# A change to a kernel

A Trainium2 kernel in raw Bass. Each change is traced through the code before it is run; then its result is given, and at the end why.

## The inputs

The reference program's inputs, by name, type and shape:

~~~text
L0_attn_x: float32 [2, 1024, 512]
L0_attn_Wq: float32 [512, 512]
L0_attn_Wk: float32 [512, 512]
L0_attn_Wv: float32 [512, 512]
L0_attn_Wg: float32 [512, 512]
L0_attn_Wo: float32 [512, 512]
L0_attn_gamma: float32 [512]
L0_attn_beta: float32 [512]
L0_ffn_base_w: float32 [512, 512]
L0_ffn_base_b: float32 [512]
L0_ffn_router_w: float32 [8, 512]
L0_ffn_router_b: float32 [8]
L0_ffn_lora_A: float32 [8, 512, 16]
L0_ffn_lora_B: float32 [8, 16, 512]
L1_attn_Wq: float32 [512, 512]
L1_attn_Wk: float32 [512, 512]
L1_attn_Wv: float32 [512, 512]
L1_attn_Wo: float32 [512, 512]
L1_attn_Wbeta: float32 [512, 16]
L1_attn_ln_w: float32 [16, 32]
L1_attn_ln_b: float32 [16, 32]
L1_attn_Wg1: float32 [512, 32]
L1_attn_Wg2: float32 [32, 512]
L1_attn_norm_w: float32 [512]
L1_ffn_gate_weight: float32 [16, 512]
L1_ffn_e_score_correction_bias: float32 [16]
L1_ffn_gate_proj: float32 [16, 352, 512]
L1_ffn_up_proj: float32 [16, 352, 512]
L1_ffn_down_proj: float32 [16, 512, 352]
L1_ffn_shared_gate_w: float32 [704, 512]
L1_ffn_shared_up_w: float32 [704, 512]
L1_ffn_shared_down_w: float32 [512, 704]
~~~

## The kernel

This version passes the check below. Parts that the changes do not touch are left out, as marked.

~~~python
from contextlib import ExitStack
import numpy as np
import concourse.bass as bass
from concourse import mybir
ALU = mybir.AluOpType
ACT = mybir.ActivationFunctionType
F32 = mybir.dt.float32
F32R = mybir.dt.float32r
U32 = mybir.dt.uint32
AX = mybir.AxisListType.X
P = 128
B, L, D, H = 2, 1024, 512, 16
DH = D // H
KC = D // P
NT = L // P
HG = P // DH
# ... lines 17 to 20 left out
TTT = 16
NCH = P // TTT
MOE_E, MOE_I, MOE_G, TOP = 16, 352, 4, 6
NS = 2
SLOTS = 2 * P
FULL = (B * L * TOP + MOE_E * (SLOTS - 1)) // SLOTS
PAIRS = (FULL + 2) // 2
TILES = 2 * PAIRS + 2
# ... lines 29 to 39 left out
class Phase:
# ... lines 41 to 48 left out
    def sb(self, name, shape, dt=F32):
        return self.stack.enter_context(self.nc.sbuf_tensor(f"{self.name}_{name}", shape, dt))
# ... lines 51 to 63 left out
        last = pe.matmul(out, hi(c), wlo(c), start=False, stop=stop and c == n - 1, skip_group_check=True)
# ... lines 65 to 100 left out
        self.eps = eps
# ... lines 102 to 138 left out
        self.nc, self.eps = nc, eps
# ... lines 140 to 160 left out
def gated_recurrence(nc, K, bank, a):
# ... lines 162 to 168 left out
    ph = Phase(nc, "gla")
# ... lines 170 to 197 left out
    with nc.Block() as block:
# ... lines 199 to 237 left out
        def _(pool):
# ... lines 239 to 249 left out
            def states(n):
                b, first = n % 2, (NSUB + 1) * n
                def scaled(out, in_, c):
# ... lines 253 to 561 left out
def lora_and_projections(nc, K, bank, a):
# ... lines 563 to 570 left out
    ph = Phase(nc, "ffn")
# ... lines 572 to 583 left out
    q3, kn, sq, sg = ph.sb2("q3", [P, D]), ph.sb2("kn", [P, D]), ph.sb2("sq", [P, D]), ph.sb2("sg", [P, D])
    qe, one = ph.sb2("qe", [P, D]), ph.sb("one", [P, 1])
    kw = ph.sb2("kw", [P, 6, H])
    te = ph.sb2("te", [P, HG, KC, DH + 1])
# ... lines 588 to 590 left out
    kk, own = ph.sb2("kk", [P, D]), ph.sb("own", [P, HG])
# ... lines 592 to 607 left out
    consts = ph.counter("consts", 16 * 8)
    ones_made = ph.counter("ones", 1)
    with nc.Block() as block:
# ... lines 611 to 626 left out
                sp.wait_ge(s["kk"][b].sem, s["kk"][b].now(i))
# ... lines 628 to 632 left out
                sp.dma_start(rows("te", i, b), te[b][:].rearrange("p j g d -> p (j g d)")).then_inc(s["stored"][b].sem, 16)
# ... lines 634 to 647 left out
        def _(pool):
# ... lines 649 to 663 left out
                pool.wait_ge(s["te"][b].sem, s["te"][b].now(i))
# ... lines 665 to 668 left out
            def centred(b, i):
                pool.wait_ge(s["tm"][b].sem, s["tm"][b].now(i))
                body = te[b][:, :, :, 0:DH]
                nc.gpsimd.tensor_tensor(body, body, tm[b][:].unsqueeze(3).to_broadcast([P, HG, KC, DH]), ALU.subtract).then_inc(s["tc"][b].sem, 1)
# ... lines 673 to 686 left out
        def _(act):
            act.wait_ge(consts.sem, consts.now(1))
            act.wait_ge(ones_made.sem, ones_made.now(1))
            nc.scalar.preload_act_table_set("natural_log_exp_and_others")
            def lead_x1(b, i):
                act.wait_ge(s["x1T"][b].sem, s["x1T"][b].now(i))
                act.wait_ge(s["q"][b].sem, s["q"][b].last(i))
                nc.scalar.copy(xh[b][:].rearrange("p c t -> p (c t)"), bk[b][3][:]).then_inc(s["x1h"][b].sem, 1)
            def soft(b, i):
                act.wait_ge(s["neg"][b].sem, s["neg"][b].now(i))
                nc.scalar.activation(ex[b][:], lg[b][:], ACT.Exp, bias=neg[b][:, 0:1]).then_inc(s["ex"][b].sem, 1)
            def lead_mid(b, i):
                act.wait_ge(s["midT"][b].sem, s["midT"][b].now(i))
                nc.scalar.copy(mh[b][:], bk[b][3][:, 0:P]).then_inc(s["mh"][b].sem, 1)
            def lead_x2(b, i):
                act.wait_ge(s["x2T"][b].sem, s["x2T"][b].now(i))
                nc.scalar.copy(xh[b][:].rearrange("p c t -> p (c t)"), bk[b][0][:]).then_inc(s["x2h"][b].sem, 1)
            def keys_squared(b, i):
                act.wait_ge(s["bg"][b].sem, s["bg"][b].now(i))
                nc.scalar.copy(g1[b][:], bk[b][1][:, H:H + DH]).then_inc(s["g1"][b].sem, 1)
                act.wait_ge(s["k"][b].sem, s["k"][b].now(i))
                nc.scalar.activation(sq[b][:], bk[b][3][:], ACT.Square).then_inc(s["sq"][b].sem, 1)
            def keys_root(b, i):
# ... lines 710 to 712 left out
                nc.scalar.activation(kw[b][:, 2], kw[b][:, 1], ACT.Exp, scale=-0.5).then_inc(s["kn3"][b].sem, 1)
            def sigmoid(b, i, dst, src, e, log, made):
                nc.scalar.activation(dst[:], src, ACT.Exp, scale=-1.0).then_inc(s[e][b].sem, 1)
                act.wait_ge(s[e][b].sem, s[e][b].now(i))
                nc.scalar.activation(dst[:], dst[:], ACT.Ln, bias=one[:, 0:1]).then_inc(s[log][b].sem, 1)
                act.wait_ge(s[log][b].sem, s[log][b].now(i))
                nc.scalar.activation(dst[:], dst[:], ACT.Exp, scale=-1.0).then_inc(s[made][b].sem, 1)
            def gate_inputs(b, i):
                nc.scalar.activation(kw[b][:, 5], bk[b][1][:, 0:H], ACT.Exp, scale=-1.0).then_inc(s["eta_e"][b].sem, 1)
# ... lines 722 to 724 left out
            def turned(b, i, more):
                act.wait_ge(s["g1Tp"][b].sem, s["g1Tp"][b].now(i))
                nc.scalar.copy(g1T[b][:], bk[b][3][0:DH, 0:P]).then_inc(s["g1T"][b].sem, 1)
# ... lines 728 to 730 left out
                nc.scalar.copy(kk[b][:].rearrange("p (j g d) -> p g j d", j=HG, d=DH), by_chunk(kn[b][:])).then_inc(s["kk"][b].sem, 1)
# ... lines 732 to 738 left out
            def half(front, back, more=True):
                if back:
                    lead_x2(*back)
                if front:
                    soft(*front)
                if back:
                    keys_squared(*back)
                if front:
                    lead_mid(*front)
                if back:
                    keys_root(*back)
                    gate_inputs(*back)
                if front:
                    nx[front[0]].guesses(nc, act, front[1])
                if back:
                    turned(*back, more)
# ... lines 755 to 763 left out
        def _(dve):
            dve.wait_ge(consts.sem, consts.now(1))
            def trail_x1(b, i):
                dve.wait_ge(s["x1h"][b].sem, s["x1h"][b].now(i))
                nc.vector.tensor_tensor(xl[b][:].rearrange("p c t -> p (c t)"), bk[b][3][:],
                                        xh[b][:].bitcast(F32).rearrange("p c t -> p (c t)"), ALU.subtract).then_inc(s["x1l"][b].sem, 1)
# ... lines 770 to 772 left out
            def route(b, i):
# ... lines 774 to 787 left out
                nc.vector.tensor_tensor(mid[b][:].rearrange("p (e r) -> p e r", e=EXPERTS),
                                        bk[b][1][:, 0:P].rearrange("p (e r) -> p e r", e=EXPERTS),
                                        ex[b][:].unsqueeze(2).to_broadcast([P, EXPERTS, RANK]), ALU.mult).then_inc(s["mid"][b].sem, 1)
            def trail_mid(b, i):
                dve.wait_ge(s["mh"][b].sem, s["mh"][b].now(i))
                nc.vector.tensor_tensor(ml[b][:], bk[b][3][:, 0:P], mh[b][:].bitcast(F32), ALU.subtract).then_inc(s["ml"][b].sem, 1)
# ... lines 794 to 802 left out
            def trail_x2(b, i):
                dve.wait_ge(s["x2h"][b].sem, s["x2h"][b].now(i))
                nc.vector.tensor_tensor(xl[b][:].rearrange("p c t -> p (c t)"), bk[b][0][:],
                                        xh[b][:].bitcast(F32).rearrange("p c t -> p (c t)"), ALU.subtract).then_inc(s["x2l"][b].sem, 1)
            def keys(b, i):
                dve.wait_ge(s["sq"][b].sem, s["sq"][b].now(i))
                step("ss", b, i, nc.vector.tensor_reduce(kw[b][:, 0], heads_of(sq[b][:]), AX, ALU.add))
                nc.vector.tensor_scalar(kw[b][:, 0], kw[b][:, 0], 1e-6, None, ALU.add).then_inc(s["kn1"][b].sem, 1)
                dve.wait_ge(s["kn3"][b].sem, s["kn3"][b].now(i))
                step("kn4", b, i, nc.vector.tensor_tensor(kw[b][:, 3], kw[b][:, 2], kw[b][:, 2], ALU.mult))
                step("m1b", b, i, nc.vector.tensor_tensor(kw[b][:, 3], kw[b][:, 3], kw[b][:, 0], ALU.mult))
                step("m2b", b, i, nc.vector.tensor_scalar(kw[b][:, 3], kw[b][:, 3], -0.5, 1.5, ALU.mult, ALU.add))
                step("kr", b, i, nc.vector.tensor_tensor(kw[b][:, 4], kw[b][:, 3], kw[b][:, 2], ALU.mult))
                dve.wait_ge(s["kk"][b].sem, s["kk"][b].last(i))
                step("kn", b, i, nc.vector.tensor_tensor(heads_of(kn[b][:]), heads_of(bk[b][3][:]),
                                                      kw[b][:, 4].unsqueeze(2).to_broadcast([P, H, DH]), ALU.mult))
# ... lines 819 to 825 left out
            def targets(b, i):
                dve.wait_ge(s["kn"][b].sem, s["kn"][b].now(i))
                dve.wait_ge(s["v"][b].sem, s["v"][b].now(i))
                nc.vector.tensor_tensor(te[b][:, :, :, 0:DH].rearrange("p j g d -> p g j d"), by_chunk(bk[b][0][:]),
                                        by_chunk(kn[b][:]), ALU.subtract).then_inc(s["te"][b].sem, 1)
# ... lines 831 to 834 left out
            def half(front, back, more=True):
                if back:
                    trail_x2(*back)
                if front:
                    route(*front)
                    trail_mid(*front)
                if back:
                    keys(*back)
                if back:
                    targets(*back)
                if front:
                    norm_stats(*front)
                if back:
                    gates(*back)
                if front:
                    norm_apply(*front)
                if back:
                    means(*back)
                if back and more:
                    trail_x1(back[0], back[1] + 1)
# ... lines 855 to 863 left out
        def _(pe):
            pe.wait_ge(consts.sem, consts.now(1))
# ... lines 866 to 892 left out
            def turns(b, i, more):
# ... lines 894 to 901 left out
                pe.wait_ge(s["te"][b].sem, s["te"][b].now(i))
# ... lines 903 to 907 left out
            def half(front, back, more=True):
                if back:
                    b, i = back
                    pe.wait_ge(s["sg_e"][b].sem, s["sg_e"][b].last(i))
                    turn(b, i, x2[b], bk[b][0], "x2", "x2T")
                if front:
                    ffn(*front)
                if back:
                    projections(*back)
                if front:
                    lora_lead(*front)
                if back:
                    times(bk[back[0]][0][:], back[0], "Wv3").then_inc(s["v"][back[0]].sem, 1)
                if front:
                    lora(*front)
                if back:
                    times(bk[back[0]][2][:], back[0], "Wq3").then_inc(s["q"][back[0]].sem, 1)
                    turns(*back, more)
            turn_x1(1, 1)
            turn_x1(0, 1)
            half((1, 1), None)
            with pe.Fori(1, NT) as i:
                half((0, i), (1, i))
                half((1, i + 1), (0, i))
            half((0, NT), (1, NT), more=False)
            half(None, (0, NT), more=False)
    ph.end()
    top.close()
def ttt_recurrence(nc, K, bank, a):
# ... lines 937 to 961 stand in the diff
    def keys(n, g, b):
        f, r = place(n)
        return KQ[f][:, 0, b, r, g]
    def queries(n, g, b):
        f, r = place(n)
        return KQ[f][:, 1, b, r, g]
    def rows(name, i):
        return a[name][i * B * P:(i + 1) * B * P, :]
# ... lines 970 to 976 stand in the diff
                if i >= 2:
                    sp.wait_ge(s["QS"], ST * (i - 1))
                    sp.wait_ge(s["KK"], ST * (i - 1))
                for k, name in enumerate(("ks", "qs")):
                    for b in range(B):
                        dst = KQ[f][:, k, b].rearrange("p n g t -> p (n g t)")
                        sp.dma_start(dst, rows(name, i)[b * P:(b + 1) * P, :]).then_inc(in_KQ[f], 16)
                sp.wait_ge(cleared[f], 1)
                if i >= 2:
                    sp.wait_ge(s["u"], ST * (i - 1))
                    sp.wait_ge(s["SU"], ST * (i - 1))
                for b in range(B):
                    keys_src = a["kk"][(i * B + b) * R64:(i * B + b + 1) * R64, :].rearrange("(j t) (n d) -> j t n d", j=HG, d=DH)
                    goal_src = rows("te", i)[b * P:(b + 1) * P, :].rearrange("(n t) (j e) -> j t n e", t=TTT, j=HG)
                    for j in range(HG):
                        r = slice(b * R64 + j * TTT, b * R64 + (j + 1) * TTT)
                        sp.dma_start(te[f][r].rearrange("t n g e -> t n (g e)"), goal_src[j]).then_inc(in_te[f], 16)
                        sp.dma_start(kk[f][r, :, :, j].rearrange("t n g d -> t (n g) d"), keys_src[j]).then_inc(in_te[f], 16)
            def store(i):
                sp.wait_ge(s["qh"], ST * (i + 1))
                for b in range(B):
                    dst = rows("qh", i)[b * P:(b + 1) * P, :].rearrange("(n t) (j e) -> j t n e", t=TTT, j=HG)
                    for j in range(HG):
                        r = slice(b * R64 + j * TTT, b * R64 + (j + 1) * TTT)
                        sp.dma_start(dst[j], qh[i % 2][r].rearrange("t n g e -> t n (g e)")).then_inc(qh_out[i % 2], 16)
            load(0)
            load(1)
            for i in range(NI):
                store(i)
                if i + 2 < NI:
                    load(i + 2)
            for f in range(2):
                sp.wait_ge(qh_out[f], 16 * 8 * NI // 2)
        @block.gpsimd
        def _(pool):
# ... lines 1012 to 1035 stand in the diff
            for n in range(STEPS):
                f, r = place(n)
# ... lines 1038 to 1044 stand in the diff
                if r == 0 and n >= 2 * ST:
                    act.wait_ge(qh_out[f], 16 * 8 * (n // (2 * ST)))
                nc.scalar.copy(qh[f][:, r].rearrange("p g e -> p (g e)"), bQ[:, 0:P]).then_inc(s["qh"], 1)
# ... lines 1048 to 1054 stand in the diff
                return t.unsqueeze(2).to_broadcast([P, G, DH])
# ... lines 1056 to 1101 stand in the diff
                return slice(b * R64, (b + 1) * R64)
# ... lines 1103 to 1121 stand in the diff
                keys_times(bA, n, lambda g, b: queries(n, g, b), "A")
                if n + 1 < STEPS:
                    if place(n + 1)[1] == 0:
# ... lines 1125 to 1135 stand in the diff
                pe.wait_ge(s["S"], n + 1)
                if n + 1 < STEPS:
                    keys_times_state(n + 1).then_inc(s["KS"], 1)
                if n:
                    pe.wait_ge(s["qh"], n)
                queries_times_state(n)
                pe.wait_ge(s["u"], n + 1)
# ... lines 1143 to 1161 stand in the diff
                    prepare(n + 1)
    nc.clear_and_free_semaphores([*s.values(), *cleared, *in_KQ, *in_te, *qh_out])
    ph.end()
def attention_output(nc, K, bank, a):
    top = ExitStack()
    wh = top.enter_context(nc.sbuf_tensor("out_w_hi", [P, KC, D], F32R))
    wl = top.enter_context(nc.sbuf_tensor("out_w_lo", [P, KC, D], F32R))
    load_split(nc, "out_w", [(a["Wo3"], wh[:].rearrange("p c n -> p (c n)"), wl[:].rearrange("p c n -> p (c n)"))])
    ph = Phase(nc, "out")
    bk = [bank[0:4], bank[4:8]]
    ident = ph.sb("ident", [P, P])
    w_all, b_all, norm_w = ph.sb("w_all", [P, D]), ph.sb("b_all", [P, D]), ph.sb("norm_w", [P, KC])
    eps6, eps5 = ph.sb("eps6", [P, 1]), ph.sb("eps5", [P, 1])
    names = ["qh", "q3", "sg", "x2"]
    t = {n: ph.sb2(n, [P, D]) for n in names}
    xc, sq, og, oT, r, x3T = (ph.sb2(n, [P, D]) for n in ("xc", "sq", "og", "oT", "r", "x3T"))
    wg, qg = ph.sb2("wg", [P, D]), ph.sb2("qg", [P, D])
# ... lines 1179 to 1182 left out
    for n, per in [("in", 16 * 3), ("x2_in", 16), ("s1", 1), ("xc", 1), ("sq", 1), ("s2", 1), ("sd", 1), ("rs", 1), ("hat", 1), ("ow", 1), ("wg", 1),
# ... lines 1184 to 1186 left out
    consts = ph.counter("consts", 16 * 4)
    epsed = ph.counter("eps", 2)
    def rows(name, i, b):
        return a[name][bass.ds((i * 2 + (b - 2)) * P, P), :]
    def by_place(v):
        return v.rearrange("p (g j e) -> p j g e", g=KC, j=HG)
    def placed(v):
        return v.rearrange("p (j g e) -> p j g e", g=KC, j=HG)
    def each_head(v):
        return v.unsqueeze(2).to_broadcast([P, H, DH])
    with nc.Block() as block:
        @block.sync
        def _(sp):
            for dst, src in ((ident, K["ident"]), (w_all, a["w_all"]), (b_all, a["b_all"]), (norm_w, a["norm_w"])):
                sp.dma_start(dst[:], src).then_inc(consts.sem, 16)
# ... lines 1202 to 1226 left out
        def _(pool):
# ... lines 1228 to 1230 left out
            pool.wait_ge(consts.sem, consts.now(1))
# ... lines 1232 to 1246 left out
        def _(act):
            act.wait_ge(consts.sem, consts.now(1))
            act.wait_ge(epsed.sem, epsed.now(1))
            def square(b, i, src, got, made):
                act.wait_ge(s[got][b].sem, s[got][b].now(i))
                nc.scalar.activation(sq[b][:], src[b][:], ACT.Square).then_inc(s[made][b].sem, 1)
            def root(b, i, col, got, made):
                act.wait_ge(s[got][b].sem, s[got][b].now(i))
                nc.scalar.activation(w[b][:, col + 1], w[b][:, col], ACT.Sqrt, scale=1.0 / DH, bias=eps6[:, 0:1]).then_inc(s[made][b].sem, 1)
            def scaled(b, i):
                act.wait_ge(s["oTp"][b].sem, s["oTp"][b].now(i))
                for c in range(KC):
                    last = nc.scalar.activation(oT[b][:, c * P:(c + 1) * P], bk[b][0][:, c * P:(c + 1) * P], ACT.Identity,
                                                scale=norm_w[:, c:c + 1])
                last.then_inc(s["oT"][b].sem, 1)
            def root_x(b, i):
                act.wait_ge(s["mv"][b].sem, s["mv"][b].now(i))
                nc.scalar.activation(mv[b][:, 2:3], mv[b][:, 1:2], ACT.Sqrt, bias=eps5[:, 0:1]).then_inc(s["sd3"][b].sem, 1)
            def turned(b, i):
                act.wait_ge(s["x3Tp"][b].sem, s["x3Tp"][b].now(i))
                act.wait_ge(s["stored"][b].sem, s["stored"][b].last(i))
                nc.scalar.copy(x3T[b][:], bk[b][2][:]).then_inc(s["x3T"][b].sem, 1)
            def half(front, back):
                if back:
                    root(*back, 4, "s3", "sd2")
                    scaled(*back)
                if front:
                    square(*front, xc, "xc", "sq")
                    root(*front, 1, "s2", "sd")
                    square(*front, og, "og", "sq2")
                if back:
                    root_x(*back)
                    turned(*back)
# ... lines 1280 to 1287 left out
        def _(dve):
            dve.wait_ge(consts.sem, consts.now(1))
# ... lines 1290 to 1298 left out
            def unit(b, i):
                dve.wait_ge(s["sq"][b].sem, s["sq"][b].now(i))
                step("s2", b, i, nc.vector.tensor_reduce(w[b][:, 1], heads_of(sq[b][:]), AX, ALU.add))
                dve.wait_ge(s["sd"][b].sem, s["sd"][b].now(i))
                step("rs", b, i, nc.vector.reciprocal(w[b][:, 3], w[b][:, 2]))
                step("hat", b, i, nc.vector.tensor_tensor(heads_of(xc[b][:]), heads_of(xc[b][:]), each_head(w[b][:, 3]), ALU.mult))
# ... lines 1305 to 1315 left out
            def split(b, i):
                dve.wait_ge(s["oT"][b].sem, s["oT"][b].now(i))
                step("oh", b, i, nc.vector.tensor_copy(oh[b][:].rearrange("p c t -> p (c t)"), oT[b][:]))
                nc.vector.tensor_tensor(ol[b][:].rearrange("p c t -> p (c t)"), oT[b][:],
                                        oh[b][:].bitcast(F32).rearrange("p c t -> p (c t)"), ALU.subtract).then_inc(s["ol"][b].sem, 1)
            def norm(b, i):
# ... lines 1322 to 1330 left out
                nc.vector.tensor_scalar(r[b][:], r[b][:], mv[b][:, 0:1], mv[b][:, 3:4], ALU.subtract, ALU.mult).then_inc(s["x3"][b].sem, 1)
            def half(front, back):
                if back:
                    rms(*back)
                    split(*back)
                if front:
                    centre(*front)
                    unit(*front)
                if back:
                    norm(*back)
# ... lines 1341 to 1347 left out
        def _(pe):
            pe.wait_ge(consts.sem, consts.now(1))
# ... lines 1350 to 1366 left out
class Routing:
    def __init__(self, nc, ph, dve, bank, w6, slot6, expert_row):
        N = B * NT
        self.nc, self.dve, self.bank, self.w6, self.slot6, self.expert_row = nc, dve, bank, w6, slot6, expert_row
        self.bias = ph.sb("bias", [P, MOE_E])
# ... lines 1372 to 1376 left out
        self.c1, self.c2 = ph.sb("c1", [P, N, MOE_E, MOE_E]), ph.sb("c2", [P, N // 2, MOE_E, MOE_E])
# ... lines 1378 to 1382 left out
        self.scored, self.chain, self.chosen, self.counted, self.counts_read, self.placed = (
            nc.alloc_semaphore(name=f"route_{n}") for n in ("scored", "chain", "chosen", "counted", "counts_read", "placed"))
# ... lines 1385 to 1410 left out
    def larger(self, vals, m):
        half = B * NT // 2
# ... lines 1413 to 1456 left out
        earlier = self.view(self.c2, B * NT, MOE_E)
# ... lines 1458 to 1498 left out
def shared_experts(nc, K, bank, a, acc, w6, slot6, x_row, y_row, expert_row, xh, xl):
    N, NB = B * NT, 4
    TB = N * P // NB
    ph = Phase(nc, "moe")
    GU, DN = 2 * KC * MOE_I, 3 * D
# ... lines 1504 to 1508 left out
    before, ones = ph.sb("before", [P, P]), ph.sb("ones", [P, P])
    ident, pair, table = ph.sb("ident", [P, P]), ph.sb("pair", [P, N, TOP, 2]), ph.sb("table", [TILES, SLOTS, 2])
# ... lines 1511 to 1514 left out
    gate_in, consts, freed, lead, trail, logits_made, logits_out, logits_turned, given, listed, turned, rows_made = (
        nc.alloc_semaphore(name=f"slots_{n}") for n in
# ... lines 1517 to 1688 left out
def routed_experts(nc, K, bank, a, x_row, y_row, expert_row):
    ph = Phase(nc, "routed")
    GU, DN, NR = 2 * KC * MOE_I, 3 * D, (MOE_E + NS) * P
# ... lines 1692 to 1698 left out
    zero, ident = ph.sb("zero", [P, DN]), ph.sb("ident", [P, P])
# ... lines 1700 to 1705 left out
    asked, consts, zeroed = (nc.alloc_semaphore(name=f"routed_{n}") for n in ("asked", "consts", "zeroed"))
    with nc.Block() as block:
        @block.sync
        def _(sp):
            sp.dma_start(ident[:], K["ident"]).then_inc(consts, 16)
# ... lines 1711 to 1751 left out
        def _(act):
# ... lines 1753 to 1758 left out
            nc.scalar.copy(guh[0][:].rearrange("p a c n -> p (a c n)"), guf[0][:]).then_inc(s["guh"].sem, 1)
            act.wait_ge(s["turned"].sem, s["turned"].part(1, 1))
            turned_lead(0, s["xh"].sem)
            with act.Fori(1, PAIRS + 1) as i:
                for r in range(2):
# ... lines 1764 to 1766 left out
                    nc.scalar.copy(guh[q][:].rearrange("p a c n -> p (a c n)"), guf[q][:]).then_inc(s["guh"].sem, 1)
                    for c, (o, m) in enumerate(ICH):
# ... lines 1769 to 1771 left out
                        if c == 0:
                            act.wait_ge(dn_in[r], 16 * i)
                            act.wait_ge(s["dn"].sem, s["dn"].part(i, 2 * r))
                            nc.scalar.copy(dnh[r][:].rearrange("p c n -> p (c n)"), dnf[r][:]).then_inc(s["dnh"].sem, 1)
                        act.wait_ge(s["prod"].sem, s["prod"].part(i, 3 * r + c + 1))
                        nc.scalar.copy(ih[r][0:m, c], sil[(3 * r + c) % 2][0:m]).then_inc(s["ih"].sem, 1)
# ... lines 1778 to 1780 left out
                    for h in range(2):
                        act.wait_ge(s["dn"].sem, s["dn"].part(i, 2 * r + h + 1))
                        nc.scalar.copy(y[r][:, h], y_bank[h][:]).then_inc(s["y"].sem, 1)
        @block.vector
        def _(dve):
# ... lines 1786 to 1795 left out
            nc.vector.memset(zero[:], 0.0).then_inc(zeroed, 1)
            dve.wait_ge(zeroed, 7)
            for dst in (dnh[1], dnl[1], ih[1], il[1]):
                nc.vector.tensor_copy(dst[:].rearrange("p c n -> p (c n)"), zero[:, 0:3 * dst.shape[2]]).then_inc(zeroed, 1)
            for q in range(2):
                nc.vector.tensor_copy(y[q][:].rearrange("p h d -> p (h d)"), zero[:, 0:2 * D]).then_inc(zeroed, 1)
            dve.wait_ge(s["guh"].sem, s["guh"].part(1, 1))
            nc.vector.tensor_tensor(gul[0][:].rearrange("p a c n -> p (a c n)"), guf[0][:],
                                    guh[0][:].bitcast(F32).rearrange("p a c n -> p (a c n)"), ALU.subtract).then_inc(s["gul"].sem, 1)
            dve.wait_ge(s["xh"].sem, s["xh"].part(1, 1))
            turned_trail(0, s["xl"].sem)
            with dve.Fori(1, PAIRS + 1) as i:
                for r in range(2):
# ... lines 1809 to 1817 left out
                    nc.vector.tensor_tensor(gul[q][:].rearrange("p a c n -> p (a c n)"), guf[q][:],
                                            guh[q][:].bitcast(F32).rearrange("p a c n -> p (a c n)"), ALU.subtract).then_inc(s["gul"].sem, 1)
                    for c, (o, m) in enumerate(ICH):
# ... lines 1821 to 1823 left out
                        if c == 0:
                            dve.wait_ge(s["dnh"].sem, s["dnh"].part(i, r + 1))
                            nc.vector.tensor_tensor(dnl[r][:].rearrange("p c n -> p (c n)"), dnf[r][:],
                                                    dnh[r][:].bitcast(F32).rearrange("p c n -> p (c n)"), ALU.subtract).then_inc(s["dnl"].sem, 1)
                        dve.wait_ge(s["ih"].sem, s["ih"].part(i, 3 * r + c + 1))
                        nc.vector.tensor_tensor(il[r][0:m, c], sil[k][0:m], ih[r][0:m, c].bitcast(F32), ALU.subtract).then_inc(s["il"].sem, 1)
# ... lines 1830 to 1832 left out
        def _(pe):
# ... lines 1834 to 1839 left out
            pe.wait_ge(consts, 16)
# ... lines 1841 to 1865 left out
    nc.clear_and_free_semaphores([*x_in, *gu_in, *dn_in, *y_out, asked, consts, zeroed])
    ph.end()
def experts(nc, K, bank, a):
# ... lines 1869 to 1884 left out
    ph = Phase(nc, "last")
    y = [ph.sb(f"y{k}", [P, TOP, D]) for k in range(4)]
    st, mv, rs, eps = ph.sb("st", [P, N, 6]), ph.sb("mv", [P, N, 2]), ph.sb("rs", [P, 2, N]), ph.sb("eps", [P, 1])
    less = ph.sb("less", [P, N])
    added, stats, aggr, root, negated, centred, inv, done, stored = (
        nc.alloc_semaphore(name=f"last_{n}") for n in ("added", "stats", "aggr", "root", "negated", "centred", "inv", "done", "stored"))
    y_in = [nc.alloc_semaphore(name=f"last_y_in{k}") for k in range(4)]
    with nc.Block() as block:
# ... lines 1893 to 1900 left out
        def _(dve):
            nc.vector.memset(eps[:], 1e-5)
            def inverse(m):
                dve.wait_ge(root, 2 * m + 2)
                nc.vector.reciprocal(rs[:, 1, 2 * m:2 * m + 2], rs[:, 0, 2 * m:2 * m + 2]).then_inc(inv, 1)
# ... lines 1906 to 1923 left out
        def _(act):
            nc.scalar.preload_act_table_set("sqrt_and_others")
            def roots(m):
                for n in (2 * m, 2 * m + 1):
                    act.wait_ge(aggr, n + 1)
                    nc.scalar.activation(rs[:, 0, n:n + 1], mv[:, n, 1:2], ACT.Sqrt, bias=eps[:, 0:1]).then_inc(root, 1)
                    nc.scalar.mul(less[:, n:n + 1], mv[:, n, 0:1], -1.0).then_inc(negated, 1)
            def normed(m):
                for n in (2 * m, 2 * m + 1):
                    act.wait_ge(negated, n + 1)
                    nc.scalar.activation(acc[:, n], acc[:, n], ACT.Identity, bias=less[:, n:n + 1]).then_inc(centred, 1)
                act.wait_ge(inv, m + 1)
                for n in (2 * m, 2 * m + 1):
                    act.wait_ge(centred, n + 1)
                    nc.scalar.activation(acc[:, n], acc[:, n], ACT.Copy, scale=rs[:, 1, n:n + 1]).then_inc(done, 1)
# ... lines 1939 to 1948 left out
                pool.dma_start(a["out"][b, i * P:(i + 1) * P, :], acc[:, n]).then_inc(stored, 16)
            pool.wait_ge(stored, 16 * N)
    ph.stack.close()
    top.close()
def shape_constants():
    N = B * NT
    tok = np.arange(P)
    sub, mid = tok // SUB, (tok // SUB) * SUB + SUB // 2 - 1
    src, dst = tok[:, None], tok[None, :]
    same = sub[:, None] == sub[None, :]
    m = mid[None, :]
    cum = same * (((src > m) & (src <= dst)) * 1.0 - ((src > dst) & (src <= m)) * 1.0)
    edges = [-1, *(np.arange(NSUB) * SUB + SUB // 2 - 1), P - 1]
    sel = np.stack([(tok > lo) & (tok <= hi) for lo, hi in zip(edges[:-1], edges[1:])], 1)
    return {
        "ident": np.eye(P),
# ... lines 1965 to 1972 stand in the diff
        "order": np.broadcast_to(np.arange(EXPERTS), (P, EXPERTS)),
        "before": src < dst,
        "ones": np.ones((P, P)),
        "token": tok[:, None],
        "filled": np.broadcast_to(np.arange(B * L // SLOTS) * SLOTS, (P, B * L // SLOTS)),
        "tiles": np.broadcast_to(np.arange(TILES), (P, TILES)),
        "pair": np.stack(np.broadcast_arrays((np.arange(N)[None, :] * P + tok[:, None])[:, :, None],
                                             ((np.arange(N)[None, :] * P + tok[:, None]) * TOP)[:, :, None] + np.arange(TOP)), 3).reshape(P, -1),
        "free": np.stack(np.broadcast_arrays(0, NOWHERE + np.arange(TILES * SLOTS)), 1),
        "heads": (tok[:, None] // DH) == (tok[None, :] // DH),
    }
def by_feature(w):
    n = w.shape[0] // P
    return np.ascontiguousarray(w.reshape(n, P, -1).transpose(1, 0, 2).reshape(P, -1))
def layout(x):
    x = {k: np.asarray(v) for k, v in x.items()}
    tok = x["L0_attn_x"].reshape(B, NT, P, D).transpose(1, 0, 2, 3)
    a = {"x": tok.reshape(-1, D)}
    a["xT"] = tok.reshape(NT, B, P, KC, P).transpose(0, 1, 4, 3, 2).reshape(-1, D)
# ... lines 1992 to 1995 left out
    def on_all(v):
        return np.broadcast_to(v, (P, v.size))
    a["base"] = by_feature(x["L0_ffn_base_w"].T)
    a["base_b"], a["router_b"] = on_all(x["L0_ffn_base_b"]), on_all(x["L0_ffn_router_b"])
    ar = np.concatenate([x["L0_ffn_lora_A"].transpose(1, 0, 2).reshape(D, -1), x["L0_ffn_router_w"].T], 1)
    a["AR"] = by_feature(np.pad(ar, ((0, 0), (0, FULL_RATE - ar.shape[1]))))
# ... lines 2002 to 2005 left out
    a["BG"] = by_feature(np.concatenate([x["L1_attn_Wbeta"], x["L1_attn_Wg1"]], 1))
    a["Wg2"] = x["L1_attn_Wg2"]
    for n in ("ln_w", "ln_b"):
        v = x[f"L1_attn_{n}"].reshape(KC, HG, DH).transpose(1, 0, 2).reshape(1, HG, 1, KC * DH)
        a[n] = np.broadcast_to(v, (B, HG, TTT, KC * DH)).reshape(P, KC * DH)
    for n in ("w", "b"):
        a[n + "_all"] = on_all(x["L1_attn_ln_" + n].reshape(KC, HG, DH).transpose(1, 0, 2).reshape(-1))
# ... lines 2013 to 2024 left out
def build(nc, a, out):
# ... lines 2026 to 2029 left out
    a["kk"] = nc.dram_tensor("mid_kk", (B * NT * HG * TTT, NCH * P), F32).ap()
# ... lines 2031 to 2033 left out
    with ExitStack() as ctx:
        bank = [ctx.enter_context(nc.psum_tensor(f"bank{k}", [P, D], F32)) for k in range(8)]
# ... lines 2036 to 2050 left out
~~~

## The check

Each version is built for the chip and then run in the instruction-level simulator with its race detector on. The run must end, and the outputs must be finite and agree with the reference within bounds. A version can fail by a data race, a semaphore race, a deadlock, NaN or inf, wrong values, a read of memory that it has not written, or a refusal by the build. The simulator fills memory that was never written with NaN and refuses most reads of bytes that still belong to an earlier tile.

## Change 1, to the kernel above

~~~diff
--- before.py
+++ after.py
@@ -937,25 +937,25 @@
     ST, NI = NCH, NT
     STEPS, HALF = ST * NI, ST // 2
     ph = Phase(nc, "ttt")
-    bS, bQ, bA, bC = bank[0:4]
-    bH = bank[4:6]
+    bS, (bQ, bA, bC), bH = bank[0:2], bank[2:5], bank[5:7]
     G = KC
-    R64 = HG * TTT
-    tri, seq = ph.sb("tri", [P, R64]), ph.sb("seq", [P, 2])
+    R64, R32, NP = HG * TTT, HG * TTT // 2, 2
+    tri = ph.sb("tri", [P, R32])
     w_row, w2 = ph.sb("w_row", [P, G, DH]), ph.sb("w2", [P, G, DH])
-    zero = ph.sb("zero", [P, 2 * P])
+    zero = ph.sb("zero", [P, P])
     KQ = ph.sb2("KQ", [P, 2, B, ST, G, R64])
     kk = ph.sb2("kk", [P, ST, G, HG, DH])
     te = ph.sb2("te", [P, ST, G, DH + 1])
     qh = ph.sb2("qh", [P, ST, G, DH])
-    S = ph.sb("S", [P, G, B, DH])
-    am, cross = ph.sb("am", [P, G, R64]), ph.sb("cross", [P, G, R64])
-    u, ub = ph.sb("u", [P, G, DH]), ph.sb("ub", [P, G, B, DH])
-    c1, c2, c3, c4, c5, c6 = (ph.sb(f"c{k}", [P, G, DH]) for k in range(6))
-    eps, m, re = ph.sb("eps", [P, 1]), ph.sb("m", [P, 6, G]), ph.sb("re", [P, G])
+    S = ph.sb("S", [P, B, G, DH])
+    am, cross = ph.sb("am", [P, G, R32]), ph.sb("cross", [P, G, R32])
+    u = ph.sb("u", [P, G, DH])
+    squares, pair, scaled = (ph.sb(n, [P, 2, G, DH]) for n in ("squares", "pair", "scaled"))
+    c1, c2, c3, c4 = (ph.sb(f"c{k}", [P, G, DH]) for k in range(4))
+    eps, m, re = ph.sb("eps", [P, 1]), ph.sb("m", [P, 5, G]), ph.sb("re", [P, G])
     s = {n: nc.alloc_semaphore(name=f"ttt_{n}") for n in (
-        "consts", "zero", "eps", "w2", "s0", "S", "KH", "KS", "QS", "A", "KK", "cross", "sq", "s2", "sd", "xw", "r1", "v1", "rs", "re",
-        "t", "hat", "gw", "p", "r2", "q", "v2", "u", "ub", "am", "SU", "AU", "qh")}
+        "consts", "zero", "eps", "w2", "s0", "S", "KH", "KS", "QS", "A", "KK", "cross", "sq", "kh", "sums", "sd", "xw", "v1", "rs", "re",
+        "t", "gw", "p", "r2", "q", "v2", "u", "am", "SU", "AU", "qh")}
     cleared, in_KQ, in_te, qh_out = ([nc.alloc_semaphore(name=f"ttt_{n}{f}") for f in range(2)] for n in ("cleared", "in_KQ", "in_te", "qh_out"))
     def place(n):
         return n // ST % 2, n % ST
@@ -970,7 +970,7 @@
     with nc.Block() as block:
         @block.sync
         def _(sp):
-            for t, src in ((tri, K["tri"]), (seq, K["seq"]), (w_row, a["ln_w"])):
+            for t, src in ((tri, K["tri"]), (w_row, a["ln_w"])):
                 sp.dma_start(t[:] if len(t.shape) < 3 else t[:].rearrange("p g d -> p (g d)"), src).then_inc(s["consts"], 16)
             def load(i):
                 f = i % 2
@@ -1012,24 +1012,35 @@
             nc.gpsimd.memset(zero[:], 0.0).then_inc(s["zero"], 1)
             nc.gpsimd.memset(kk[0][:], 0.0).then_inc(cleared[0], 1)
             nc.gpsimd.memset(kk[1][:], 0.0).then_inc(cleared[1], 1)
+            for n in range(STEPS):
+                f, r = place(n)
+                pool.wait_ge(s["rs"], n + 1)
+                if r == 0:
+                    pool.wait_ge(in_te[f], 16 * 16 * (n // (2 * ST) + 1))
+                if n:
+                    pool.wait_ge(s["u"], n)
+                nc.gpsimd.tensor_tensor(re[:], m[:, 3], te[f][:, r, :, DH], ALU.mult).then_inc(s["re"], 1)
         @block.scalar
         def _(act):
             nc.scalar.preload_act_table_set("sqrt_and_others")
             def deviation(n):
                 act.wait_ge(s["KH"], n + 1)
-                if n:
-                    act.wait_ge(s["r2"], n)
-                nc.scalar.activation(c2[:].rearrange("p g e -> p (g e)"), bH[n % 2][:, 0:P], ACT.Square).then_inc(s["sq"], 1)
-                act.wait_ge(s["s2"], n + 1)
-                nc.scalar.activation(m[:, 2], m[:, 1], ACT.Sqrt, scale=1.0 / DH, bias=eps[:, 0:1]).then_inc(s["sd"], 1)
+                nc.scalar.activation(squares[:, 0].rearrange("p g e -> p (g e)"), bH[n % 2][:, 0:P], ACT.Square).then_inc(s["sq"], 1)
+                if n:
+                    act.wait_ge(s["t"], n)
+                nc.scalar.copy(pair[:, 1].rearrange("p g e -> p (g e)"), bH[n % 2][:, 0:P]).then_inc(s["kh"], 1)
+                act.wait_ge(s["sums"], n + 1)
+                nc.scalar.activation(m[:, 2], m[:, 0], ACT.Sqrt, scale=1.0 / DH, bias=eps[:, 0:1]).then_inc(s["sd"], 1)
             def state(n):
                 act.wait_ge(s["SU"], n)
                 if n:
                     act.wait_ge(s["QS"], n)
                     act.wait_ge(s["KS"], n + 1)
                 else:
-                    act.wait_ge(s["s0"], 1)
-                nc.scalar.copy(S[:].rearrange("p g b e -> p (g b e)"), bS[:, 0:2 * P]).then_inc(s["S"], 1)
+                    act.wait_ge(s["s0"], B)
+                for b in range(B):
+                    last = nc.scalar.copy(S[:, b].rearrange("p g e -> p (g e)"), bS[b][:, 0:P])
+                last.then_inc(s["S"], 1)
             state(0)
             act.wait_ge(s["eps"], 1)
             deviation(0)
@@ -1038,7 +1049,7 @@
                 if n + 1 < STEPS:
                     act.wait_ge(s["KK"], n + 1)
                     act.wait_ge(s["KH"], n + 1)
-                    nc.scalar.copy(cross[:].rearrange("p g n -> p (g n)"), bC[:, 0:G * R64]).then_inc(s["cross"], 1)
+                    nc.scalar.copy(cross[:].rearrange("p g n -> p (g n)"), bC[:, 0:G * R32]).then_inc(s["cross"], 1)
                     deviation(n + 1)
                     state(n + 1)
                 act.wait_ge(s["AU"], n + 1)
@@ -1048,7 +1059,7 @@
         @block.vector
         def _(dve):
             nc.vector.memset(eps[:], 1e-6).then_inc(s["eps"], 1)
-            dve.wait_ge(s["consts"], 16 * 3)
+            dve.wait_ge(s["consts"], 16 * 2)
             nc.vector.tensor_tensor(w2[:], w_row[:], w_row[:], ALU.mult).then_inc(s["w2"], 1)
             dve.wait_ge(s["w2"], 1)
             def over_e(t):
@@ -1056,46 +1067,42 @@
             for n in range(STEPS):
                 f, r = place(n)
                 kh = bH[n % 2][:, 0:P].rearrange("p (g e) -> p g e", g=G)
+                dve.wait_ge(s["KH"], n + 1)
+                nc.vector.tensor_tensor(squares[:, 1], kh, w2[:], ALU.mult).then_inc(s["xw"], 1)
+                dve.wait_ge(s["xw"], n + 1)
                 dve.wait_ge(s["sq"], n + 1)
-                nc.vector.tensor_reduce(m[:, 1], c2[:], AX, ALU.add).then_inc(s["s2"], 1)
-                nc.vector.tensor_tensor(c3[:], kh, w2[:], ALU.mult).then_inc(s["xw"], 1)
-                dve.wait_ge(s["xw"], n + 1)
-                nc.vector.tensor_reduce(m[:, 4], c3[:], AX, ALU.add).then_inc(s["r1"], 1)
-                dve.wait_ge(s["r1"], n + 1)
-                nc.vector.scalar_tensor_tensor(c4[:], over_e(m[:, 4]), -1.0 / DH, c3[:], ALU.mult, ALU.add).then_inc(s["v1"], 1)
+                nc.vector.tensor_reduce(m[:, 0:2].rearrange("p k g -> p (k g)"), squares[:].rearrange("p k g e -> p (k g) e"), AX, ALU.add).then_inc(s["sums"], 1)
+                dve.wait_ge(s["sums"], n + 1)
+                nc.vector.scalar_tensor_tensor(pair[:, 0], over_e(m[:, 1]), -1.0 / DH, squares[:, 1], ALU.mult, ALU.add).then_inc(s["v1"], 1)
                 dve.wait_ge(s["sd"], n + 1)
+                if n:
+                    dve.wait_ge(s["re"], n)
                 nc.vector.reciprocal(m[:, 3], m[:, 2]).then_inc(s["rs"], 1)
                 dve.wait_ge(s["v1"], n + 1)
+                dve.wait_ge(s["kh"], n + 1)
                 dve.wait_ge(s["rs"], n + 1)
-                nc.vector.tensor_tensor(c3[:], c4[:], over_e(m[:, 3]), ALU.mult).then_inc(s["t"], 1)
-                nc.vector.tensor_tensor(c1[:], kh, over_e(m[:, 3]), ALU.mult).then_inc(s["hat"], 1)
+                nc.vector.tensor_tensor(scaled[:], pair[:], m[:, 3].unsqueeze(1).unsqueeze(3).to_broadcast([P, 2, G, DH]), ALU.mult).then_inc(s["t"], 1)
                 if r == 0:
                     dve.wait_ge(in_te[f], 16 * 16 * (n // (2 * ST) + 1))
                 dve.wait_ge(s["t"], n + 1)
-                nc.vector.tensor_tensor(c3[:], c3[:], te[f][:, r, :, 0:DH], ALU.add).then_inc(s["gw"], 1)
-                nc.vector.tensor_tensor(re[:], m[:, 3], te[f][:, r, :, DH], ALU.mult).then_inc(s["re"], 1)
-                dve.wait_ge(s["hat"], n + 1)
+                nc.vector.tensor_tensor(c1[:], scaled[:, 0], te[f][:, r, :, 0:DH], ALU.add).then_inc(s["gw"], 1)
                 dve.wait_ge(s["gw"], n + 1)
-                nc.vector.tensor_tensor(c2[:], c3[:], c1[:], ALU.mult).then_inc(s["p"], 1)
+                nc.vector.tensor_tensor(c2[:], c1[:], scaled[:, 1], ALU.mult).then_inc(s["p"], 1)
                 dve.wait_ge(s["p"], n + 1)
-                nc.vector.tensor_reduce(m[:, 5], c2[:], AX, ALU.add).then_inc(s["r2"], 1)
+                nc.vector.tensor_reduce(m[:, 4], c2[:], AX, ALU.add).then_inc(s["r2"], 1)
                 dve.wait_ge(s["r2"], n + 1)
-                nc.vector.tensor_tensor(c5[:], c1[:], over_e(m[:, 5]), ALU.mult).then_inc(s["q"], 1)
+                nc.vector.tensor_tensor(c3[:], scaled[:, 1], over_e(m[:, 4]), ALU.mult).then_inc(s["q"], 1)
                 dve.wait_ge(s["q"], n + 1)
-                nc.vector.scalar_tensor_tensor(c6[:], c5[:], 1.0 / DH, c3[:], ALU.mult, ALU.subtract).then_inc(s["v2"], 1)
+                nc.vector.scalar_tensor_tensor(c4[:], c3[:], 1.0 / DH, c1[:], ALU.mult, ALU.subtract).then_inc(s["v2"], 1)
                 if n:
                     dve.wait_ge(s["SU"], n)
                     dve.wait_ge(s["AU"], n)
                 dve.wait_ge(s["re"], n + 1)
                 dve.wait_ge(s["v2"], n + 1)
-                nc.vector.tensor_tensor(u[:], c6[:], over_e(re[:]), ALU.mult).then_inc(s["u"], 1)
-                dve.wait_ge(s["u"], n + 1)
-                if n + 1 < STEPS:
-                    nc.vector.tensor_tensor(ub[:], u[:].unsqueeze(2).to_broadcast([P, G, B, DH]),
-                                            seq[:].unsqueeze(1).unsqueeze(3).to_broadcast([P, G, B, DH]), ALU.mult).then_inc(s["ub"], 1)
+                nc.vector.tensor_tensor(u[:], c4[:], over_e(re[:]), ALU.mult).then_inc(s["u"], 1)
                 dve.wait_ge(s["A"], n + 1)
-                nc.vector.tensor_tensor(am[:], bA[:, 0:G * R64].rearrange("p (g n) -> p g n", g=G),
-                                        tri[:].unsqueeze(1).to_broadcast([P, G, R64]), ALU.mult).then_inc(s["am"], 1)
+                nc.vector.tensor_tensor(am[:], bA[:, 0:G * R32].rearrange("p (g n) -> p g n", g=G),
+                                        tri[:].unsqueeze(1).to_broadcast([P, G, R32]), ALU.mult).then_inc(s["am"], 1)
         @block.tensor
         def _(pe):
             def half(b):
@@ -1103,19 +1110,24 @@
             def keys_times_state(n):
                 for g in range(G):
                     for b in range(B):
-                        last = pe.matmul(bH[n % 2][half(b), g * DH:(g + 1) * DH], keys(n, g, b), S[:, g, b, :],
+                        last = pe.matmul(bH[n % 2][half(b), g * DH:(g + 1) * DH], keys(n, g, b), S[:, b, g, :],
                                          start=(g == 0), stop=False, skip_group_check=True)
                 return last
             def queries_times_state(n):
                 for g in range(G):
                     for b in range(B):
-                        last = pe.matmul(bQ[half(b), g * DH:(g + 1) * DH], queries(n, g, b), S[:, g, b, :],
+                        last = pe.matmul(bQ[half(b), g * DH:(g + 1) * DH], queries(n, g, b), S[:, b, g, :],
                                          start=(g == 0), stop=False, skip_group_check=True)
                 last.then_inc(s["QS"], 1)
+            def quarters():
+                for b in range(B):
+                    for p in range(NP):
+                        yield b, p, slice((b * NP + p) * R32, (b * NP + p + 1) * R32)
             def keys_times(out, n, other, made):
                 for g in range(G):
-                    for b in range(B):
-                        last = pe.matmul(out[half(b), g * R64:(g + 1) * R64], keys(n, g, b), other(g, b),
+                    for b, p, q in quarters():
+                        feats, toks = slice(p * NP * DH, (p + 1) * NP * DH), slice(p * R32, (p + 1) * R32)
+                        last = pe.matmul(out[q, g * R32:(g + 1) * R32], keys(n, g, b)[feats, toks], other(g, b)[feats, toks],
                                          start=True, stop=True, skip_group_check=True)
                 last.then_inc(s[made], 1)
             def prepare(n):
@@ -1125,11 +1137,12 @@
                         pe.wait_ge(in_KQ[place(n + 1)[0]], 16 * 4 * ((n + 1) // (2 * ST) + 1))
                     keys_times(bC, n, lambda g, b: keys(n + 1, g, b), "KK")
             pe.wait_ge(s["zero"], 1)
-            pe.matmul(bS[:, 0:2 * P], zero[:, 0:P], zero[:], start=True, stop=False, skip_group_check=True).then_inc(s["s0"], 1)
+            for b in range(B):
+                pe.matmul(bS[b][:, 0:P], zero[:], zero[:], start=True, stop=False, skip_group_check=True).then_inc(s["s0"], 1)
             pe.wait_ge(in_KQ[0], 16 * 4)
             pe.wait_ge(s["S"], 1)
             keys_times_state(0).then_inc(s["KS"], 1)
-            pe.matmul(bH[0][:, 0:P], zero[:, 0:P], zero[:, 0:P], start=False, stop=True, skip_group_check=True).then_inc(s["KH"], 1)
+            pe.matmul(bH[0][:, 0:P], zero[:], zero[:], start=False, stop=True, skip_group_check=True).then_inc(s["KH"], 1)
             prepare(0)
             for n in range(STEPS):
                 f, r = place(n)
@@ -1143,19 +1156,20 @@
                 if n + 1 < STEPS:
                     pe.wait_ge(s["cross"], n + 1)
                     for g in range(G):
-                        for b in range(B):
-                            last = pe.matmul(bH[(n + 1) % 2][half(b), g * DH:(g + 1) * DH], cross[half(b), g, :], u[half(b), g, :],
+                        for b, p, q in quarters():
+                            last = pe.matmul(bH[(n + 1) % 2][q, g * DH:(g + 1) * DH], cross[q, g, :], u[q, g, :],
                                              start=False, stop=True, skip_group_check=True)
                     last.then_inc(s["KH"], 1)
-                    pe.wait_ge(s["ub"], n + 1)
                     for g in range(G):
-                        last = pe.matmul(bS[:, g * B * DH:(g + 1) * B * DH], kk[f][:, r, g].rearrange("p j d -> p (j d)"),
-                                         ub[:, g].rearrange("p b e -> p (b e)"), start=False, stop=False, skip_group_check=True)
+                        for b, p, q in quarters():
+                            last = pe.matmul(bS[b][p * NP * DH:(p + 1) * NP * DH, g * DH:(g + 1) * DH],
+                                             kk[f][q, r, g, p * NP:(p + 1) * NP].rearrange("p j d -> p (j d)"), u[q, g, :],
+                                             start=False, stop=False, skip_group_check=True)
                     last.then_inc(s["SU"], 1)
                 pe.wait_ge(s["am"], n + 1)
                 for g in range(G):
-                    for b in range(B):
-                        last = pe.matmul(bQ[half(b), g * DH:(g + 1) * DH], am[half(b), g, :], u[half(b), g, :],
+                    for b, p, q in quarters():
+                        last = pe.matmul(bQ[q, g * DH:(g + 1) * DH], am[q, g, :], u[q, g, :],
                                          start=False, stop=(g == G - 1), skip_group_check=True)
                 last.then_inc(s["AU"], 1)
                 if n + 1 < STEPS:
@@ -1965,8 +1979,7 @@
         "cum": cum,
         "sel": sel,
         "causal": same & (src <= dst),
-        "tri": ((tok[:, None] // TTT) % HG == tok[None, :HG * TTT] // TTT) & (tok[:, None] % TTT <= tok[None, :HG * TTT] % TTT),
-        "seq": tok[:, None] // (HG * TTT) == np.arange(2)[None, :],
+        "tri": ((tok[:, None] // TTT) % 2 == tok[None, :2 * TTT] // TTT) & (tok[:, None] % TTT <= tok[None, :2 * TTT] % TTT),
         "low4": np.broadcast_to(np.tri(MOE_G, k=-1).reshape(1, -1), (P, MOE_G ** 2)),
         "low16": np.broadcast_to(np.tri(MOE_E, k=-1).reshape(1, -1), (P, MOE_E ** 2)),
         "own": tok[:, None] // DH == np.arange(HG)[None, :],
~~~

### Trace

1. Hunks, in diff order.
 - Banks: bS becomes bank[0:2], bQ/bA/bC banks 2 to 4, bH banks 5 and 6. `seq`, `ub`, c5 and c6 go. tri, am and cross narrow to 32 columns. zero becomes [P,P]. S becomes [P,B,G,DH]. `squares`, `pair` and `scaled` are new. Semaphores s2, r1, hat and ub go; kh and sums come.
 - SP: two constant loads.
 - Pool: a loop writes `re`.
 - ACT: Square into squares[:,0], a copy of bH into pair[:,1], root of m[:,0], state copied from two banks.
 - DVE: kh*w2 moves ahead of the `sq` wait, one reduce over both halves, one doubled multiply, wider outputs gone.
 - PE: 32-token quarters for A, KK, cross, SU and AU; two zeroing matmuls.
 - Constants: tri halved, seq removed.

2. Banks and zeroing. Eight [P,512] fp32 banks exist and seven are named, without overlap. The two zeroing matmuls write columns 0:128 of banks 0 and 1 with start=True and each increments s0, giving 2; `act.wait_ge(s["s0"], B)` waits for 2. Later SU matmuls use start=False onto set bits holding zero. Closed.

3. Do the quarters keep the values? HG=4 and TTT=16 give R64=64, R32=32, NP=2. For b=1,p=1, q is 96:128, feats is 64:128 and toks is 32:64, that is heads 2 and 3. The old tri kept only equal heads, so every dropped product was masked. The new tri compares (tok//16)%2 with column//16 over 32 columns: token 112 is head 3, giving 1, which matches columns 16:32. The result is the same set of pairs.

4. The state update: kk[f][q, r, g, 2:4] has 32 rows and 64 columns, u[q,g,:] has 32 rows and 32 columns, and the output is bS[1][64:128, g*32:...]. That is features of heads 2 and 3 of batch 1. Batch separation, formerly made by seq, now comes from the row slices and the separate banks. Values hold.

5. Do two row tiles meet in one bank and quadrant? In SU, bank b and half p is written only by row group b*2+p. In cross and AU, row group q writes quadrant q. In A and KK, rows 0:64 write quadrants 0 and 2, rows 64:128 write 1 and 3. The Trainium skill's TensorE page gives 0/32/64/96 as tile positions for operand and output starts, so 96 is legal. In bH, start=(g==0) of keys_times_state clears both quadrants of a half before any cross product is added; the quarters follow with start=False. Closed.

6. Pool's new work: `re` = m[:,3]*te, all SBUF, legal. Trip 0 waits rs 1 and in_te[0] 256. Trip 1 waits rs 2 and u 1, so DVE has finished reading `re`. DVE's reciprocal in trip n waits `re` n before rewriting m[:,3]. The te reload waits u ST*(i-1), and each u waits `re`, so Pool's read of te is covered. The DVE constant wait of 32 equals two DMAs. Closed.

7. Reuse of the SBUF tiles. squares[:,0] of trip n+1 is written after ACT passed sums n+1, which follows the reduce that read it. pair[:,1] waits `t` n. squares[:,1] is rewritten after v1 n was waited. m[:,0] is rewritten after sd n. scaled and c1 are read by q and v2, both waited. c4 is rewritten in trip n+1 only after KH n+2, which PE gives after u n+1. No open SBUF pair is left.

8. S: both copies run on ACT and the last one increments; the skill calls that queue strict FIFO. The copies wait QS n and KS n+1, so PE has read the old S. SU n covers the PSUM writes. Closed.

9. Reads of bH. The old DVE loop began with `dve.wait_ge(s["sq"], n + 1)` and only then read kh, so ACT's Square had left the bank. Now DVE does `dve.wait_ge(s["KH"], n + 1)` and immediately `tensor_tensor(squares[:, 1], kh, w2[:], ALU.mult)`; the `sq` wait stands after it. ACT does `act.wait_ge(s["KH"], n + 1)`, then Square from bH[n % 2][:, 0:P], then a copy of the same columns. Is anything between ACT's two reads and DVE's read?

10. Trip 0: the last preparation for both is eps, w2 and state(0). KH reaches 1 once, and both engines are released by it. Bank 5, partitions 0:128, columns 0:128 are then read by ACT and by DVE. The added `if n: act.wait_ge(s["t"], n)` is for the previous trip and absent at 0. The `kh` semaphore is waited by DVE only after its own read. Middle trip n=5: both wait KH 6 and read bank 6; DVE has finished with `am` 5, ACT with cross 5, and neither waits for the other's read. Last trip, n=63: KH 64, bank 6, the same. No semaphore orders the reads in either direction.

11. Both are reads, so no byte changes, but the PSUM page of the Trainium skill states that ScalarE and VectorE reading one bank × quadrant at once raise PSUM_COLLISION, read against read included, with wrong data for the readers. Here bank and all four quadrants are identical. In the printed passing code trail_x1 waits x1h, trail_mid waits mh and keys waits sq before DVE reads a bank ACT reads; this change drops exactly that kind of wait.

12. Does PE overwrite bH early? keys_times_state(n+1) writes the other bank, last read in trip n-1, and PE has waited u n, which follows the reads of kh through t. Closed. No wait cycle appears: Pool waits rs then DVE waits re, and trip n of Pool needs u n.

13. Weighing: values, SBUF reuse, counts and tile positions hold. The one open pair is ACT's Square (and copy) against DVE's kh product on bank 5 or 6, released together by KH from the first trip. The forecast is a PSUM bank conflict; the remaining doubt is whether the check counts two reads.

Verdict before the run: it fails with a data race (chance of passing: 22 in 100).

### Result

The version failed with a data race.

~~~text
PsumBankConflict: PSUM bank conflict (core 0): Activation READ(bank5) and the earlier DVE READ(bank5) both use PSUM bank 5, partitions 0-31, and nothing orders them: the earlier instruction is DVE instruction #1074 and engine Activation is only synchronized with DVE instructions through #1072.
Prior Instruction I-7890 : DVE TensorTensor wait:S[ttt_KH]>=1 out=[dt.float32@ttt_squares_set+128:[[256, 128], [1, 128]]] in=[dt.float32@bank5_set:[[512, 128], [1, 128]], dt.float32@ttt_w2_set:[[128, 128], [1, 128]]] op=AluOpType.mult  update:S[ttt_xw]++1
Current Instruction I-6863 : ACT Activation wait:S[ttt_KH]>=1 out=[dt.float32@ttt_squares_set:[[256, 128], [1, 128]]] in=[dt.float32@bank5_set:[[512, 128], [1, 128]], 0, 1, 0] func=ActivationFunctionType.Square  update:S[ttt_sq]++1
~~~

## Trying a fix

Steps 9 to 11 found this fault. The message names its two reads of bank 5: ACT's Square, I-6863, and DVE's kh product, I-7890, both released by `ttt_KH` >= 1. ACT has synchronized only through DVE #1072, before #1074. DVE must wait for `sq` and `kh`, since the added copy reads the bank too.

~~~diff
--- before.py
+++ after.py
@@ -1069,7 +1069,8 @@
                 kh = bH[n % 2][:, 0:P].rearrange("p (g e) -> p g e", g=G)
                 dve.wait_ge(s["KH"], n + 1)
+                dve.wait_ge(s["sq"], n + 1)
+                dve.wait_ge(s["kh"], n + 1)
                 nc.vector.tensor_tensor(squares[:, 1], kh, w2[:], ALU.mult).then_inc(s["xw"], 1)
                 dve.wait_ge(s["xw"], n + 1)
-                dve.wait_ge(s["sq"], n + 1)
                 nc.vector.tensor_reduce(m[:, 0:2].rearrange("p k g -> p (k g)"), squares[:].rearrange("p k g e -> p (k g) e"), AX, ALU.add).then_inc(s["sums"], 1)
                 dve.wait_ge(s["sums"], n + 1)
@@ -1080,5 +1081,4 @@
                 nc.vector.reciprocal(m[:, 3], m[:, 2]).then_inc(s["rs"], 1)
                 dve.wait_ge(s["v1"], n + 1)
-                dve.wait_ge(s["kh"], n + 1)
                 dve.wait_ge(s["rs"], n + 1)
                 nc.vector.tensor_tensor(scaled[:], pair[:], m[:, 3].unsqueeze(1).unsqueeze(3).to_broadcast([P, 2, G, DH]), ALU.mult).then_inc(s["t"], 1)
~~~

DVE now reads bH only after both ACT reads, and ACT's next read of that bank comes two trips later, past `t`. ACT's copy in trip n needs only KH n+1 and `t` n, from the previous DVE trip, so no cycle forms. The moved `kh` wait still guards pair[:, 1]. Other bank and SBUF pairs recount as ordered; the remaining risk is a second fault hidden by this early stop, such as in the row tiles. Chance of passing: 87 in 100.

The patched version passed the check.

The run confirms that ordering DVE's kh product behind ACT's two reads clears the check, with values within bounds; the patched version was not run on a chip. The patch cures the fault. It gives up the product's overlap with the Square and the copy. The forecast's "needs only KH n+1 and `t` n" is false: ACT's queue first passes earlier waits, such as `eps` 1 for n = 0 and, for n above 0, `KK` n before the cross copy. No cycle arises from them.

## Why change 1 failed

The PSUM page of the Trainium skill gives the deciding rule: two engines reading one bank × quadrant need an order, although neither changes a byte. In the kernel before the change, `dve.wait_ge(s["sq"], n + 1)` stood before the kh product, and ACT's deviation read that bank only in the Square, so that one wait was enough. The added copy gives ACT a second read, which `sq` does not cover.

A chip would be harmed if the reads overlapped: the skill measured PSUM_COLLISION for ScalarE read with VectorE read, with mostly wrong data for the readers. This version on a chip: not run.

The trace in hindsight. The forecast was right, and for the real cause: steps 9, 10 and 11 decide the case and hold. Step 3 is false in "every dropped product was masked": the tri masks only the dropped token pairs of A. `cross` is copied from bC with no tri, so its products across heads must be zero by the layout of KQ. The slice `feats` also drops 64 of the 128 feature rows inside the pairs that A and cross keep, and no tri covers those terms; they too must be zero by that layout. The code that fills KQ's source rows is left out, so step 3's "The result is the same set of pairs" does not settle the values, and the values part of step 13 rests on that layout for A and for the cross term. The patched version keeps these slices and its outputs agree with the reference within bounds, so the run bears the values out where the step's argument does not. The bank numbers, STEPS = 64 and the counts recounted are right. The failing run settles step 13's doubt whether two reads count.

To carry over. When a DVE read of a PSUM bank is moved ahead of its wait on ACT's read of the same bank and quadrant, check that some other wait orders it, before or after, against every ACT read of that bank and quadrant, an added one included; a common wait on the PE's increment releases both engines and orders neither.
